# A change to a kernel

A Trainium2 kernel in raw Bass. Each change is traced through the code before it is run; then its result is given, and at the end why.

## The inputs

From the reference program:

~~~python
kernel_name = 'mk_conv_preact_d2_conv_nchw512_r4_0d3fc5'
~~~

The reference program's inputs, by name, type and shape:

~~~text
x: float32 [16, 128, 16, 16]
L0_conv_g_norm: float32 [128]
L0_conv_q_w1: float32 [128, 128]
L0_conv_q_dw: float32 [128, 1, 3, 3]
L0_conv_k_w1: float32 [128, 128]
L0_conv_k_dw: float32 [128, 1, 3, 3]
L0_conv_v_w1: float32 [128, 128]
L0_conv_v_dw: float32 [128, 1, 3, 3]
L0_conv_out_w: float32 [128, 128]
L0_conv_g_out: float32 [128]
L1_conv_w_qkv: float32 [384, 128]
L1_conv_w_dw: float32 [384, 1, 5, 5]
L1_conv_w_pw: float32 [384, 8, 1, 1]
L1_conv_w_proj: float32 [128, 256]
L1_conv_bn_gamma: float32 [128]
L1_conv_bn_beta: float32 [128]
L1_conv_bn_mean: float32 [128]
L1_conv_bn_var: float32 [128]
~~~

## The kernel

This version passes the check below. Parts that the changes do not touch are left out, as marked.

~~~python
from contextlib import ExitStack
import concourse.bass as bass
from concourse import mybir
F32 = mybir.dt.float32
F32R = mybir.dt.float32r
I32 = mybir.dt.int32
ALU = mybir.AluOpType
ACT = mybir.ActivationFunctionType
AX = mybir.AxisListType
P = 128
C = 128
B, HH, WW = 16, 16, 16
NPOS = HH * WW
PAIRS = B // 2
PC = 2 * NPOS
XL, XH = 4, 4
CG = 8
NG = 3 * C // CG
GT = C // CG
NQ = 4
QC = C // NQ
NS = NG // 2
TS = GT // 2
HC = C // 2
UC = NS * CG
US = 256
CHUNK = 8
NC = NS // CHUNK
XQ = 4
QN = B * HH // XQ
GR = (0, 0), (0, 1), (1, 0), (1, 1)
VARIANT = 1, 0, 0, 2
# ... lines 33 to 35 left out
K0, K1 = 3, 5
PITCH = 8
PAD = 16
FRONT1 = 11
X_BANKS = 0, 1, 3
SETS_AHEAD = 2
GN1 = ((0, 2, 8), (2, 5, 10), (5, 8, 13))
KV_AT = 320
TSLOTS = 4
EPS = 1e-5
ATT_EPS = 1e-15
RSQRT_MAGIC = 1595932665.0
N0, N1 = -0.703952253, 0.703952253 * 2.38924456
H0, H1, H2 = 0.375, -1.25, 1.875
def conv_blocks_kernel(nc, x, g_norm, q_w1, q_dw, k_w1, k_dw, v_w1, v_dw, out_w, g_out,
                       w_qkv, w_dw, w_pw, w_proj, bn_gamma, bn_beta, bn_mean, bn_var, out):
    ctx = ExitStack()
    with ctx:
        def sb(name, shape, dt=F32):
            return ctx.enter_context(nc.sbuf_tensor(name, shape, dt))
        def sem(name):
            return ctx.enter_context(nc.semaphore(name))
# ... lines 58 to 61 left out
        tband = sb("tband", [P, TSLOTS, K1 * 3 * QC])
# ... lines 63 to 70 left out
        rows0 = nc.dram_tensor("tap_rows0", (CG, n0), F32).ap()
        rows1 = nc.dram_tensor("tap_rows1", (CG, n1), F32).ap()
# ... lines 73 to 107 left out
        ring_a, ring_b, ring_c, ring_d, ring_e = (rings[:, n] for n in range(5))
# ... lines 109 to 113 left out
        with nc.sbuf_tensor("cin", [P, NC, XH, XQ, CHUNK, QN], F32) as cin:
# ... lines 115 to 119 left out
        cpos = [t[:, :].rearrange("p (i x c) -> p i x c", i=PAIRS, x=XL) for t in (cpos0, cpos1, cpos2)]
        banks = ctx.enter_context(nc.psum_tensor("bank", [P, 8, 512], F32))
        bank = [banks[:, n, :] for n in range(8)]
# ... lines 123 to 157 left out
        s_tb = sem("band_ready")
        s_da = sem("odd_quads_of_first_quarters")
        s_db = [sem(f"last_odd_quads_of_chunk{n}") for n in range(NC)]
        s_grp = sem("conv_sets_done")
        s_ce = sem("conv_banks_free")
# ... lines 163 to 192 left out
        s_qc1 = sem("b_q_channel_major")
# ... lines 194 to 202 left out
        def tile(t, xl):
            return t[:, xl * P:(xl + 1) * P]
        def image(t, b):
            return t.rearrange("p (n y b) -> p n y b", b=2, y=HH)[:, :, :, b]
        def image3(t, b):
            return t.rearrange("p (l h y b) -> p l h y b", l=XL, h=XH, b=2)[:, :, :, :, b]
        def natural(t):
            return t.rearrange("p (y h l) -> p l h y", h=XH, l=XL)
        def over_quarters(t):
            return t.unsqueeze(1).broadcast_to([P, NQ, QC])
        def by_quarter(t):
            return t.rearrange("p (h e) -> p h e", h=NQ)
        def quad(n):
            return slice(QC * n, QC * (n + 1))
        def heads_q(n):
            return cpos[0][:, :, :, quad(n)].rearrange("p i x (h d) -> p (i x) h d", d=HD0)
        def over_heads(t, n):
            return t[:, n].unsqueeze(3).broadcast_to([P, PAIRS * XL, 2, HD0])
        def half(n):
            return slice(HC * n, HC * (n + 1))
        def kv_sums(n):
            t = bank[6][:, KV_AT:KV_AT + 2 * (QC + 1)] if n < PAIRS else bank[4][:, 0:2 * (QC + 1)]
            return t.rearrange("p (b c) -> p b c", b=2)
        def unit(n):
            return banks[:, 2 * n:2 * n + 2, :].rearrange("p b n -> p (b n)").rearrange("p (l z) -> p l z", l=XL)
        def blocks(t):
            return t.rearrange("p (x c) -> p x c", c=QC)
        def odd_quads(queue, g, r, to, q, done):
            frm = to - 1 if r == 0 else (to + 1) % XH
            queue.dma_start(cin[quad(2 * g + r), :, to, q], cin[quad(2 * g + 1 - r), :, frm, q]).then_inc(done, 16)
        def both_odd_quads(queue, g, r, c):
            to, frm = (cin[quad(2 * g + n), c, :, XQ - 1] for n in (r, 1 - r))
            queue.dma_start(to[:, 1:4:2], frm[:, 2::-2] if r else frm[:, 0:3:2]).then_inc(s_db[c], 16)
        @block.sync
        def _(sp):
            for n in range(4):
                sp.dma_start(xin[:, n * 1024:(n + 1) * 1024].rearrange("p (b n) -> p b n", b=4),
                             x[4 * n:4 * n + 4].rearrange("b c h w -> c b (h w)")).then_inc(s_x[n], 16)
            sp.wait_ge(s_z0, 1)
            sp.dma_start(rows0, zrow0).then_inc(s_r0, 16)
            sp.wait_ge(s_z1, 1)
            sp.dma_start(rows1, zrow1).then_inc(s_r1, 16)
            def spread(rows, ks, done):
                size = NS * ks * PITCH
                for g in range(2):
                    for r in range(2):
                        for l in range(XL):
                            o = PAD + g * size + ks // 2 - 2 - l + 4 * (1 - r)
                            at = QC * (2 * g + r) + CG * l
                            sp.dma_start(taps[at:at + CG, 0:size], rows[:, o:o + size]).then_inc(done, 16)
            def odd_quads_of_block(b):
                for q in range(XQ - 1):
                    sp.wait_ge(s_cin, 2 * PAIRS * b + 4 * (q + 1))
                    for to in (1, 3):
                        for g, r in GR:
                            odd_quads(sp, g, r, to, q, s_da)
                sp.wait_ge(s_cin, 2 * PAIRS * (b + 1))
                for r in range(2):
                    both_odd_quads(sp, 0, r, 0)
                for c in range(1, NC):
                    for g, r in GR:
                        both_odd_quads(sp, g, r, c)
            sp.wait_ge(s_r0, 16)
            spread(rows0, K0, s_t0)
            odd_quads_of_block(0)
            sp.wait_ge(s_r1, 16)
            sp.wait_ge(s_tn, NS)
            spread(rows1, K1, s_t1)
            odd_quads_of_block(1)
            for i in range(PAIRS):
                for b in range(2):
                    sp.wait_ge(s_y, 2 * i + b + 1)
                    sp.dma_start(out[2 * i + b].rearrange("c h w -> c (h w)"),
                                 ring_b[:, i % 2, b * NPOS:(b + 1) * NPOS]).then_inc(s_out[i % 2], 16)
            for n in range(2):
                sp.wait_ge(s_out[n], 16 * PAIRS)
        @block.gpsimd
        def _(pool):
            g = nc.gpsimd
            links = [0]
            def link(ins):
                links[0] += 1
                ins.then_inc(s_pool, 1)
                pool.wait_ge(s_pool, links[0])
            g.memset(mean4[:, :], 1.0 / 4)
# ... lines 288 to 290 left out
            def block_diagonal(m, w):
                mw = m[:, :].rearrange("p (n w) -> p n w", w=w)
                link(g.affine_select(out=mw, in_=mw, compare_op=ALU.is_ge, fill=0.0, base=0,
                                     pattern=[[-w, P // w], [0, w]], channel_multiplier=1))
                return g.affine_select(out=mw, in_=mw, compare_op=ALU.is_ge, fill=0.0, base=w - 1,
                                       pattern=[[w, P // w], [0, w]], channel_multiplier=-1)
# ... lines 297 to 325 left out
            def band(n, ks, weight):
                if n >= TSLOTS:
                    pool.wait_ge(s_grp, n - TSLOTS + 1)
                src = taps[:, 0:NS * ks * PITCH].rearrange("p (s k n) -> p s k n", s=NS, k=ks)[:, n % NS]
                dst = tband[:, n % TSLOTS, 0:ks * 3 * QC].rearrange("p (k v z) -> p k v z", k=ks, v=3)[:, :, 0]
                g.tensor_tensor(out=dst.rearrange("p k (x o) -> p k x o", o=CG),
                                in0=src[:, :, 0:XL].unsqueeze(3).broadcast_to([P, ks, XL, CG]),
                                in1=weight.unsqueeze(1).unsqueeze(1).broadcast_to([P, ks, XL, CG]),
                                op=ALU.mult).then_inc(s_tn, 1)
            def band0(n):
                band(n, K0, mask_c[:, :])
            def band1(n):
                band(NS + n, K1, pw[:, n, :])
            def q_shift(n):
                pool.wait_ge(s_qm, n + 1)
                g.tensor_tensor(out=heads_q(n), in0=heads_q(n), in1=over_heads(qmax, n),
                                op=ALU.subtract).then_inc(s_qs, 1)
            def q_scale(n):
                pool.wait_ge(s_qr, n + 1)
                g.tensor_tensor(out=heads_q(n), in0=heads_q(n), in1=over_heads(qsum, n),
                                op=ALU.mult).then_inc(s_qn, 1)
# ... lines 347 to 356 left out
            def mask_v(i, ready, values=None):
                values = blocks(cpos[2][:, i].rearrange("p x c -> p (x c)")) if values is None else blocks(values)
                for b in range(2):
                    last = g.tensor_scalar(ring_v[:, i % 2, b, :, 0:QC], values, mask_b[:, b:b + 1], 1.0,
                                           ALU.mult, ALU.mult)
                last.then_inc(ready, 1)
            pool.wait_ge(s_ce, NS)
            for step in range(PAIRS + 4):
                if step < PAIRS:
# ... lines 366 to 370 left out
            for i in range(PAIRS):
                pool.wait_ge(s_vr, 2 * (i + 1))
                pool.wait_ge(s_cx, PAIRS) if i < 2 else pool.wait_ge(s_kv, i - 1)
                mask_v(i, s_v1, ring_b[:, i % 2, :])
                if i == 2:
# ... lines 376 to 379 left out
            for n in range(TSLOTS, NS):
                band1(n)
            pool.wait_ge(s_ce, 2 * NS)
            for i in range(1, PAIRS):
                pool.wait_ge(s_kv, PAIRS + i - 1)
                mask_v(i, s_v1)
        @block.scalar
        def _(act):
# ... lines 388 to 391 left out
            for t, w in enumerate((q_dw, k_dw, v_dw)):
                n = GT * K0 * K0
                act.dma_start(dwst0[:, t * n:(t + 1) * n].rearrange("c (g k) -> c g k", g=GT),
                              w.rearrange("(g c) a h w -> c g (a h w)", c=CG)).then_inc(s_dw, 16)
            act.dma_start(dwst1.rearrange("c (g k) -> c g k", g=NG),
                          w_dw.rearrange("(g c) a h w -> c g (a h w)", c=CG)).then_inc(s_dw, 16)
            act.dma_start(staging[:, 4 * C:7 * C].rearrange("p (t c) -> p t c", t=3),
                          w_qkv.rearrange("(t p) c -> p t c", t=3)).then_inc(s_w, 16)
# ... lines 400 to 408 left out
            a.mul(owt[:, :], bank[0][:, 3 * C:4 * C], 0.5).then_inc(s_wte, 1)
            def normed(n, src, dst):
                act.wait_ge(s_ln, n + 1)
                for xl in range(XL):
                    last = a.activation(tile(dst, xl), tile(src, xl), ACT.Identity,
                                        scale=ln_s[:, n % 2, xl:xl + 1], bias=ln_b[:, n % 2, xl:xl + 1])
                last.then_inc(s_nrm, 1)
            def xg(i):
                if i >= 2:
                    act.wait_ge(s_xgt, i - 1)
                for b in range(2 if i else 1):
                    n = 2 * i + b
                    last = a.activation(image3(ring_a[:, i % 2, :], b), natural(xin[:, n * NPOS:(n + 1) * NPOS]),
                                        ACT.Identity, scale=gn_s[:, n:n + 1], bias=gn_b[:, n:n + 1])
                last.then_inc(s_xg, 1)
            def front_normed(i):
                if i >= 2:
                    act.wait_ge(s_nrm_t, i - 1)
                normed(i, bank[X_BANKS[i % 3]][:, :], ring_b[:, i % 2, :])
            def xn(i):
                act.wait_ge(s_nrm_t, i + 1)
                if i >= 2:
                    act.wait_ge(s_qkv, 2 * (i - 1))
                a.copy(ring_c[:, i % 2, :], bank[2][:, :]).then_inc(s_xn, 1)
# ... lines 433 to 443 left out
            def last_odd_quads(b):
                act.wait_ge(s_cin, 2 * PAIRS * (b + 1))
                for r in range(2):
                    both_odd_quads(act, 1, r, 0)
            def edges(n, ks):
                act.wait_ge(s_tn, n + 1)
                dst = tband[:, n % TSLOTS, 0:ks * 3 * QC].rearrange("p (k v z) -> p k v z", k=ks, v=3)
                for e in range(2):
                    last = a.activation(dst[:, :, 1 + e], dst[:, :, 0], ACT.Copy, scale=row_edge[:, e:e + 1])
                last.then_inc(s_tb, 1)
            act.wait_ge(s_mask, 1)
            for n in range(TSLOTS):
                edges(n, K0)
            last_odd_quads(0)
# ... lines 458 to 462 left out
            for g in range(2):
                a.copy(pw[half(g), :, :].rearrange("p (t s) o -> p t s o", t=3),
                       bank[5][half(g), 0:3 * C].rearrange("p (s g t o) -> p g t s o", s=TS, g=2, t=3)[:, g])
            a.copy(wpt[:, :, :].rearrange("p t c -> p (t c)"), bank[6][:, 0:2 * C]).then_inc(s_wte, 1)
            def residual(i):
                for b in range(2):
                    last = a.copy(image3(xres[:, i, :], b),
                                  natural(xin[:, (2 * i + b) * NPOS:(2 * i + b + 1) * NPOS]))
                last.then_inc(s_xp, 1)
            act.wait_ge(s_r1, 16)
            for n in range(NS):
                if n >= TSLOTS:
                    edges(n, K0)
                if 4 <= n < 4 + PAIRS:
                    residual(n - 4)
                m = n - 9
                if m >= 0 and m % 2 == 0 and m // 2 < NQ:
                    act.wait_ge(s_qs, m // 2 + 1)
                    a.activation(heads_q(m // 2), heads_q(m // 2), ACT.Exp).then_inc(s_qe, 1)
            def k_exp(i):
                act.wait_ge(s_kn, i + 1)
                if i >= 2:
                    act.wait_ge(s_kt, i - 1)
                for b in range(2):
                    n = 2 * i + b
                    last = a.activation(image(ring_a[:, i % 2, :], b), image(bank[0][:, :], b), ACT.Exp,
                                        bias=kneg[:, n:n + 1], accum_out=ksum[:, n:n + 1])
                last.then_inc(s_ke, 1)
            def q_out(i):
                if i >= 2:
                    act.wait_ge(s_o, i - 1)
                a.copy(ring_b[:, i % 2, :], bank[1][:, :]).then_inc(s_qc, 1)
            def k_out(i):
                act.wait_ge(s_kt, i + 1)
                if i >= 2:
                    act.wait_ge(s_cx, i - 1)
                a.copy(ring_c[:, i % 2, :], bank[2][:, :]).then_inc(s_kp, 1)
            def tanh(i):
                act.wait_ge(s_o, i + 1)
                if i >= 2:
                    act.wait_ge(s_pr, i - 1)
                a.activation(ring_d[:, i % 2, :], bank[4][:, :], ACT.Tanh, scale=0.5).then_inc(s_th, 1)
            def z_normed(i):
                if i >= 2:
                    act.wait_ge(s_zt, i - 1)
                normed(PAIRS + i, bank[5 + i % 2][:, :], ring_e[:, i % 2, :])
            def xg1(i):
                act.wait_ge(s_gn, 3 + [i < i1 for i0, i1, _ in GN1].index(True))
                act.wait_ge(s_kt, PAIRS) if i < 2 else act.wait_ge(s_qkv, 2 * (PAIRS + i - 1))
                if i >= 2:
                    act.wait_ge(s_qp, i - 1)
                for b in range(2):
                    n = 2 * i + b
                    last = a.activation(image(ring_a[:, i % 2, :], b), image(xres[:, i, :], b),
                                        ACT.Identity, scale=gn_s[:, n:n + 1], bias=gn_b[:, n:n + 1])
                last.then_inc(s_xg1, 1)
            def front1(i):
                act.wait_ge(s_cx, PAIRS) if i < 2 else act.wait_ge(s_kv, i - 1)
                act.wait_ge(s_o, PAIRS) if i < 2 else act.wait_ge(s_v1, i - 1)
                for n in range(2):
                    act.wait_ge(s_cin, 2 * (PAIRS + i) + n + 1)
                    at = slice(n * PC // 2, (n + 1) * PC // 2)
                    ps = unit(n)
                    a.activation(ring_c[:, i % 2, at].rearrange("p (l c) -> p l c", l=XL),
                                 ps[:, :, HC:2 * HC], ACT.Relu)
                    a.copy(ring_b[:, i % 2, at].rearrange("p (l c) -> p l c", l=XL),
                           ps[:, :, 2 * HC:3 * HC]).then_inc(s_vr, 1)
            def raw_q_out(i):
                act.wait_ge(s_qp, i + 1)
                act.wait_ge(s_pr, PAIRS) if i < 2 else act.wait_ge(s_num, i - 1)
                a.activation(ring_d[:, i % 2, :].rearrange("p (b n y) -> p b n y", b=2, y=HH),
                             bank[4][:, :].rearrange("p (n y b) -> p b n y", b=2, y=HH), ACT.Relu).then_inc(s_q1, 1)
            def q_out1(n):
                act.wait_ge(s_qt1, n + 1)
                act.wait_ge(s_num, PAIRS + n - 1)
                a.activation(ring_d[:, n % 2, :].rearrange("p (b n y) -> p b n y", b=2, y=HH),
                             bank[3][:, :].rearrange("p (n y b) -> p b n y", b=2, y=HH), ACT.Relu).then_inc(s_qc1, 1)
            def half_out(i):
                act.wait_ge(s_ot, i + 1)
                a.copy(half0[:, i, :], bank[7][:, :]).then_inc(s_half, 1)
            for step in range(FRONT1 + PAIRS + 4):
                if 0 <= step - 3 < PAIRS:
                    tanh(step - 3)
                if 0 <= step - 1 < PAIRS:
                    q_out(step - 1)
                if 0 <= step - 5 < PAIRS:
                    z_normed(step - 5)
                if 0 <= step - 1 < PAIRS:
                    k_out(step - 1)
                if step < PAIRS:
                    k_exp(step)
                n = step - FRONT1
                if 0 <= n + 1 < PAIRS:
                    xg1(n + 1)
                if 0 <= n - 4 < PAIRS:
                    half_out(n - 4)
                if 0 <= n < PAIRS:
                    front1(n)
                    raw_q_out(n)
                if n == PAIRS - 1:
                    last_odd_quads(1)
                if 0 <= n - 4 < TSLOTS:
                    edges(NS + n - 4, K1)
            def k_relu(i):
                if i == 0:
                    act.wait_ge(s_ce, NS + 2 * TS)
                k = cpos[1][:, i].rearrange("p x c -> p (x c)")
                a.activation(k, k, ACT.Relu).then_inc(s_k1, 1)
            for n in range(TSLOTS, NS):
                edges(NS + n, K1)
                if n >= 2 * TS + TSLOTS:
                    k_relu(n - 2 * TS - TSLOTS)
            for i in range(PAIRS - TSLOTS, PAIRS):
                k_relu(i)
            for i in range(PAIRS):
                last = a.activation(xres[:, i, :], xres[:, i, :], ACT.Identity, bias=bn_bias[:, :])
            last.then_inc(s_xb, 1)
            def half1_out(i):
                act.wait_ge(s_ot, PAIRS + i + 1)
                if i >= 2:
                    act.wait_ge(s_fin, i - 1)
                a.copy(half1[:, i % 2, :], bank[7][:, :]).then_inc(s_half, 1)
            act.wait_ge(s_grp, 2 * NS)
            for step in range(PAIRS + 3):
                if 0 <= step - 2 < PAIRS:
# ... lines 588 to 591 left out
        def _(dve):
            v = nc.vector
            links = [0]
            def link(ins, meanwhile=None):
                links[0] += 1
                n = links[0]
                ins.then_inc(s_chain, 1)
                if meanwhile:
                    meanwhile.pop(0)()
                dve.wait_ge(s_chain, n)
            def rsqrt(dst, var, n, work=None):
                w, y, t = newt[:, 0, 0:n], newt[:, 1, 0:n], newt[:, 2, 0:n]
                link(v.tensor_scalar(w, var, EPS, None, ALU.add), work)
# ... lines 605 to 611 left out
                link(v.tensor_tensor(t, t, w, ALU.mult), work)
                link(v.scalar_tensor_tensor(out=dst, in0=t, scalar=N0 * H2, in1=y, op0=ALU.add, op1=ALU.mult), work)
            def tap_rows():
                dve.wait_ge(s_dw, 16 * 4)
                dve.wait_ge(s_zero, 1)
                rows = zrow0[:, PAD:PAD + NG * K0 * PITCH].rearrange("c (g s k n) -> c g s k n", g=2, s=NS, k=K0)
                src = dwst0.rearrange("c (s g k n) -> c g s k n", s=NS, g=2, k=K0)
                for g in range(2):
                    last = v.tensor_copy(rows[:, g, :, :, 0:K0], src[:, g, :, :, ::-1])
                last.then_inc(s_z0, 1)
                dve.wait_ge(s_zero, 2)
                rows = zrow1[:, PAD:PAD + NG * K1 * PITCH].rearrange("c (g t s k n) -> c g t s k n", g=2, t=3, s=TS,
                                                                    k=K1)
                src = dwst1.rearrange("c (s g t k n) -> c g t s k n", s=TS, g=2, t=3, k=K1)
                for g in range(2):
                    for t in range(3):
                        last = v.tensor_copy(rows[:, g, t, :, :, 0:K1], src[:, g, t, :, :, ::-1])
                last.then_inc(s_z1, 1)
            def small_masks():
# ... lines 631 to 638 left out
                for n in range(2):
                    v.tensor_copy(ring_v[:, n, :, :, QC], mask_b[:, :].unsqueeze(2).broadcast_to([P, 2, XL * NQ]))
                v.tensor_scalar(row_edge[:, :], row_edge[:, :], -1.0, 1.0, ALU.mult, ALU.add).then_inc(s_mask, 1)
            def fold_batchnorm():
                dve.wait_ge(s_w, 16 * 8)
                for t in range(3):
                    v.tensor_copy(pwrep[:, t], pwst[:, t, :].unsqueeze(1).broadcast_to([P, WW, CG]))
                rsqrt(bn_inv[:, :], vecs[:, 5:6], 1)
                link(v.tensor_tensor(bn_bias[:, :], bn_inv[:, :], vecs[:, 2:3], ALU.mult))
                v.tensor_scalar(wst[9].rearrange("p (g s e) -> p g s e", g=2, e=HD1),
                                wst[7].rearrange("p (s g e) -> p g s e", g=2, e=HD1), bn_bias[:, :], None, ALU.mult)
                v.tensor_scalar(wst[8], wst[8], bn_bias[:, :], None, ALU.mult).then_inc(s_bnw, 1)
                link(v.tensor_tensor(bn_inv[:, :], bn_bias[:, :], vecs[:, 4:5], ALU.mult))
                v.tensor_tensor(bn_bias[:, :], vecs[:, 3:4], bn_inv[:, :], ALU.subtract)
            def gn_aggregate(c, b0, n):
                for b in range(b0, b0 + n):
                    last = v.bn_aggr(gmv[:, b, :], gstats[:, b, :])
                last.then_inc(s_gnv, 1)
            def gn_variance(c, b0, n, ps):
                m, d = gtmp[:, 0, 0:n], gtmp[:, 1, 0:n]
                dve.wait_ge(s_gnp, 2 * c + 1)
                dve.wait_ge(s_gnv, 2 * c + 1)
                link(v.tensor_copy(m, ps[:, 0:n]))
                link(v.tensor_tensor(d, gmv[:, b0:b0 + n, 0], m, ALU.subtract))
                link(v.tensor_tensor(d, d, d, ALU.mult))
                v.tensor_tensor(gmv[:, b0:b0 + n, 1], gmv[:, b0:b0 + n, 1], d, ALU.add).then_inc(s_gnv, 1)
            def gn_scale(c, b0, n, ps, work=None):
                dve.wait_ge(s_gnp, 2 * c + 2)
                link(v.tensor_copy(gtmp[:, 2, 0:n], ps[:, B:B + n]))
                rsqrt(gn_s[:, b0:b0 + n], gtmp[:, 2, 0:n], n, work)
                v.scalar_tensor_tensor(out=gn_b[:, b0:b0 + n], in0=gtmp[:, 0, 0:n], scalar=-1.0,
                                       in1=gn_s[:, b0:b0 + n], op0=ALU.mult, op1=ALU.mult).then_inc(s_gn, 1)
            def tile_stats(n, src, xl):
                if xl == 0:
                    if n >= 1:
                        dve.wait_ge(s_lmv, n)
                    dve.wait_ge(s_xgt, n + 1) if n < PAIRS else dve.wait_ge(s_pr, n - PAIRS + 1)
                return v.bn_stats(lstats[:, xl, :], tile(src, xl))
            def moments(n, src, work, begun=0):
                for xl in range(begun, XL):
                    last = tile_stats(n, src, xl)
                link(last, work)
                if n >= 2:
                    dve.wait_ge(s_ln, n - 1)
                for xl in range(XL):
                    last = v.bn_aggr(lmv[:, xl, :], lstats[:, xl, :])
                link(last)
                v.tensor_scalar(lnw[:, n % 2, 0, :], lmv[:, :, 1], EPS, None, ALU.add)
                v.tensor_scalar(lnw[:, n % 2, 1, :], lmv[:, :, 0], -1.0, None, ALU.mult).then_inc(s_lmv, 1)
            def conv_in(n, i, ps):
                o = i % 2 * QN // 2
                v.transpose(cin[:, :, 2 * n, i // 2, :, o:o + QN // 2],
                            ps[:, :, 0:UC].rearrange("p l (s c) -> p s l c", c=CG)).then_inc(s_cin, 1)
            def x_stats(b0, b1):
                for b in range(b0, b1):
                    if b % 4 == 0:
                        dve.wait_ge(s_x[b // 4], 16)
                    last = v.bn_stats(gstats[:, b, :], xin[:, b * NPOS:(b + 1) * NPOS])
                return last
            link(x_stats(0, B // 2))
            gn_aggregate(0, 0, B // 2)
            gn_variance(0, 0, B // 2, bank[7])
            gn_scale(0, 0, B // 2, bank[7])
            dve.wait_ge(s_gn, 1)
            v.tensor_scalar(image3(ring_a[:, 0, :], 1), natural(xin[:, NPOS:2 * NPOS]), gn_s[:, 1:2], gn_b[:, 1:2],
                            ALU.mult, ALU.add).then_inc(s_xg0, 1)
            tap_rows()
            for step in range(PAIRS + 3):
                work = []
                if 0 <= step - 3 < PAIRS:
                    def convert(n, i=step - 3):
                        dve.wait_ge(s_qkv, 2 * i + n + 1)
                        conv_in(n, i, unit(2 + n))
                    work = [lambda n=n: convert(n) for n in range(2)]
                if step < PAIRS:
                    moments(step, bank[X_BANKS[step % 3]][:, :], None)
                for left in work:
                    left()
                if step == 0:
                    link(x_stats(B // 2, B))
                    gn_aggregate(1, B // 2, B // 2)
                if step == 1:
                    gn_variance(1, B // 2, B // 2, bank[7])
                if step == 2:
                    gn_scale(1, B // 2, B // 2, bank[7])
                    dve.wait_ge(s_ident, 1)
                    small_masks()
                    fold_batchnorm()
            def conv_out(n):
                dve.wait_ge(s_grp, n + 1)
                for q in range(2):
                    g = 2 * (n % TS) + q
                    last = v.transpose(cpos[n % NS // TS][:, :, :, g * CG:(g + 1) * CG],
                                       bank[2 * (n % 4) + q][:, 0:B * HH])
                last.then_inc(s_ce, 1)
            def q_max(n):
                dve.wait_ge(s_ce, 2 * n + 2)
                v.tensor_reduce(qmax[:, n], heads_q(n), op=ALU.max, axis=AX.X).then_inc(s_qm, 1)
            def q_sum(n):
                dve.wait_ge(s_qe, n + 1)
                link(v.tensor_reduce(qsum[:, n], heads_q(n), op=ALU.add, axis=AX.X))
                v.reciprocal(qsum[:, n], qsum[:, n]).then_inc(s_qr, 1)
            def k_max(i):
                dve.wait_ge(s_kq, i + 1)
                v.tensor_reduce(kneg[:, 2 * i:2 * i + 2],
                                bank[0][:, :].rearrange("p (n y b) -> p b n y", b=2, y=HH),
                                op=ALU.max, axis=AX.XY, negate=True).then_inc(s_kn, 1)
            dve.wait_ge(s_r0, 16)
            dve.wait_ge(s_r1, 16)
            for n in range(NS):
                conv_out(n)
                if n % 2 == 1 and n // 2 < NQ:
                    q_max(n // 2)
                m = n - 9
                if m >= 0 and m % 2 == 0 and m // 2 < NQ:
                    q_sum(m // 2)
            k_max(0)
            def ctx_mask(i):
                dve.wait_ge(s_ke, i + 1)
                link(v.reciprocal(krec[:, 2 * i:2 * i + 2], ksum[:, 2 * i:2 * i + 2]))
                dve.wait_ge(s_cx, i + 1)
                if i >= 2:
                    dve.wait_ge(s_o, i - 1)
                for b in range(2):
                    last = v.scalar_tensor_tensor(
                        out=by_quarter(ctxm[:, i % 2, b, 0:C]), in0=over_quarters(bank[3][:, b * QC:(b + 1) * QC]),
                        scalar=krec[:, 2 * i + b:2 * i + b + 1], in1=by_quarter(mask16[:, :]),
                        op0=ALU.mult, op1=ALU.mult)
                last.then_inc(s_cm, 1)
            def silu(i):
                dve.wait_ge(s_th, i + 1)
                v.scalar_tensor_tensor(out=ring_d[:, i % 2, :], in0=ring_d[:, i % 2, :], scalar=1.0,
                                       in1=bank[4][:, :], op0=ALU.add, op1=ALU.mult).then_inc(s_sl, 1)
            def x1(i):
                dve.wait_ge(s_zt, i + 1)
                dve.wait_ge(s_xp, i + 1)
                v.scalar_tensor_tensor(out=xres[:, i, :], in0=bank[7][:, :], scalar=vecs[:, 1:2],
                                       in1=xres[:, i, :], op0=ALU.mult, op1=ALU.add).then_inc(s_x1, 1)
            def x1_stats(i):
                dve.wait_ge(s_x1, i + 1)
                for b in range(2):
                    last = v.bn_stats(gstats[:, 2 * i + b, :], image(xres[:, i, :], b))
                for c, (i0, i1, _) in enumerate(GN1):
                    if i == i1 - 1:
                        link(last)
                        gn_aggregate(2 + c, 2 * i0, 2 * (i1 - i0))
            def kv_mask(n):
                dve.wait_ge(s_kv, n + 1)
                dve.wait_ge(s_o, PAIRS) if n < 2 else dve.wait_ge(s_num, n - 1)
                kv, size = kv_sums(n), [P, 2, NQ, QC]
                v.tensor_tensor(ctxm[:, n % 2, :, 0:C].rearrange("p b (h e) -> p b h e", h=NQ),
                                kv[:, :, 0:QC].unsqueeze(2).broadcast_to(size),
                                by_quarter(mask8[:, :]).unsqueeze(1).broadcast_to(size), ALU.mult)
                v.tensor_tensor(ctxm[:, n % 2, :, C:C + NH1],
                                mask8[:, :].rearrange("p (h d) -> p h d", d=HD1)[:, :, 0].unsqueeze(1).broadcast_to([P, 2, NH1]),
                                kv[:, :, QC:QC + 1].broadcast_to([P, 2, NH1]), ALU.mult).then_inc(s_kvm, 1)
            def attn_div(n):
                dve.wait_ge(s_num, n + 1)
                dve.wait_ge(s_zt, PAIRS) if n < 2 else dve.wait_ge(s_ot, n - 1)
                s = n % 2
                tiles = [bank[5 + b][:, 0:2 * (C + NH1)].rearrange("p (j c) -> p j c", j=2) for b in range(2)]
# ... lines 800 to 809 left out
            for step in range(FRONT1 + PAIRS + 1):
                work = []
                n = step - FRONT1
                if 0 <= step - 6 < PAIRS:
                    work.append(lambda: x1(step - 6))
                begun = 0
                for c, (i0, i1, at) in enumerate(GN1[:2]):
                    if step == at + 1 + (c == 0):
                        if 0 <= step - 4 < PAIRS:
                            begun = XL - 1
# ... lines 820 to 832 left out
                if 1 <= step < PAIRS:
                    k_max(step)
                for c, (i0, i1, at) in enumerate(GN1[:2]):
                    if step == at:
                        gn_variance(2 + c, 2 * i0, 2 * (i1 - i0), gn_sums[c])
                if 0 <= n < PAIRS:
# ... lines 839 to 844 left out
                if 0 <= n - 1 < PAIRS:
                    kv_mask(n - 1)
                i0, i1, at = GN1[2]
                if step == at:
                    gn_variance(4, 2 * i0, 2 * (i1 - i0), gn_sums[2])
                if step == at + 1:
                    gn_scale(4, 2 * i0, 2 * (i1 - i0), gn_sums[2])
                if 0 <= n - 1 < PAIRS:
                    attn_div(n - 1)
            for n in range(NS, 2 * NS):
                conv_out(n)
            dve.wait_ge(s_ce, 2 * NS)
            dve.wait_ge(s_kv, PAIRS - 1)
            for b in range(2):
                last = v.tensor_scalar(ring_v[:, 0, b, :, 0:QC], blocks(cpos[2][:, 0].rearrange("p x c -> p (x c)")),
                                       mask_b[:, b:b + 1], None, ALU.mult)
            last.then_inc(s_vfirst, 1)
            def y(i):
                dve.wait_ge(s_fin, i + 1)
                if i >= 2:
                    dve.wait_ge(s_out[i % 2], 32 * (i // 2))
                for b in range(2):
                    v.tensor_tensor(natural(ring_b[:, i % 2, b * NPOS:(b + 1) * NPOS]),
                                    bank[2][:, b * NPOS:(b + 1) * NPOS].rearrange("p (l h y) -> p l h y", l=XL, h=XH),
                                    image3(xres[:, i, :], b), ALU.add).then_inc(s_y, 1)
            dve.wait_ge(s_xb, 1)
            for step in range(PAIRS + 3):
                if 0 <= step - 3 < PAIRS:
                    y(step - 3)
                if 0 <= step - 1 < PAIRS:
                    attn_div(PAIRS + step - 1)
                if step < PAIRS:
                    kv_mask(PAIRS + step)
        @block.tensor
        def _(pe):
            t_ = nc.tensor
            def transposes(dst, src):
                for xl in range(XL):
                    last = t_.transpose(tile(dst, xl), src(xl), ident[:, :])
                return last
            def product(dst, stationary, moving, start=True, stop=True):
                return t_.matmul(dst, stationary, moving, start=start, stop=stop, skip_group_check=True)
            def gn_mean(c, k, b0, n, ps):
                pe.wait_ge(s_gnv, 2 * c + k + 1)
                product(ps[:, B * k:B * k + n], mean4[:, :], gmv[:, b0:b0 + n, k]).then_inc(s_gnp, 1)
            def units(n, rows, w, n0):
                for l in range(XL):
                    for g in range(2):
                        for r in range(2):
                            x = (XL * (2 * n + r) - 2 + l) % WW
                            at = x % XL * P + x // XL * QC
                            o = l % 2 * US
                            last = product(bank[n0 + 2 * n + l // 2][quad(2 * g + r), o:o + UC], rows[:, at:at + QC],
                                           w[:, :].rearrange("p (s g c) -> p g s c", g=2, c=CG)[:, g])
                return last
            pe.wait_ge(s_const, 1)
            for k in range(2):
                gn_mean(0, k, 0, B // 2, bank[7])
            pe.wait_ge(s_ident, 1)
            pe.wait_ge(s_w0, 16 * 5)
            for n in range(4):
                last = t_.transpose(tile(bank[0], n), wst[n], ident[:, :])
            last.then_inc(s_wt, 1)
            pe.wait_ge(s_wte, 1)
            def back(i):
                pe.wait_ge(s_nrm, i + 1)
                if i >= 1:
                    pe.wait_ge(s_xn, i)
                transposes(bank[2], lambda xl: tile(ring_b[:, i % 2, :], xl)).then_inc(s_nrm_t, 1)
            def front_units(i):
                pe.wait_ge(s_xn, i + 1)
                for n in range(2):
                    if i >= 1:
                        pe.wait_ge(s_cin, 2 * (i - 1) + n + 1)
                    if i == 0 and n == 1:
                        pe.wait_ge(s_gn, 2)
                    units(n, ring_c[:, i % 2, :], w0t, 4).then_inc(s_qkv, 1)
            for step in range(PAIRS + 3):
# ... lines 923 to 926 left out
                        pe.wait_ge(s_xg0, 1)
                    if i >= 3:
                        pe.wait_ge(s_nrm, i - 2)
                    transposes(bank[X_BANKS[i % 3]], lambda xl: tile(ring_a[:, i % 2, :], xl)).then_inc(s_xgt, 1)
                if step - 3 in (0, PAIRS - 2):
                    front_units(step - 3)
                if 0 <= step - 2 < PAIRS:
                    back(step - 2)
                if 0 <= step - 3 < PAIRS and step - 3 not in (0, PAIRS - 2):
                    front_units(step - 3)
                if step == 1:
                    gn_mean(1, 0, B // 2, B // 2, bank[7])
                if step == 2:
                    gn_mean(1, 1, B // 2, B // 2, bank[7])
            pe.wait_ge(s_nrm, PAIRS)
            pe.wait_ge(s_bnw, 1)
            pe.wait_ge(s_w, 16 * 8)
            pe.wait_ge(s_cin, 2 * PAIRS)
            for n in range(3):
                t_.transpose(tile(bank[4], n), wst[4 + n], ident[:, :])
            for n in range(3):
                product(tile(bank[5], n), pwrep[:, n].rearrange("p x c -> p (x c)"), ident[:, :])
            for n in range(2):
                last = t_.transpose(tile(bank[6], n), wst[9 - n], ident[:, :])
            last.then_inc(s_wt, 1)
            def conv(n, ks):
                s, band = n % NS, tband[:, n % TSLOTS, :]
                order = [ks // 2] + [k for k in range(ks) if k != ks // 2]
                pe.wait_ge(s_tb, n + 1)
                if s >= 4:
                    pe.wait_ge(s_ce, n - 3)
                if n == 0:
                    pe.wait_ge(s_da, (XQ - 1) * 16 * 8)
                if n == NS:
                    pe.wait_ge(s_da, 2 * (XQ - 1) * 16 * 8)
                if s % CHUNK == 0:
                    pe.wait_ge(s_db[s // CHUNK], (n // NS + 1) * 16 * 4)
                for k in order:
                    dy = k - ks // 2
                    lo, hi = max(0, -dy), min(HH, HH - dy)
                    for j in (0, 2, 1, 3):
                        o = (3 * k + VARIANT[j]) * QC
                        for g in range(2):
                            dst = bank[2 * (n % 4) + g][quad(j), 0:B * HH].rearrange("p (q i n) -> p q i n", q=XQ, i=2)
                            src = cin[half(g), s // CHUNK, j, :, s % CHUNK].rearrange("p q (i n) -> p q i n", i=2)
                            last = product(dst[:, :, :, 2 * lo:2 * hi], band[half(g), o:o + QC],
                                           src[:, :, :, 2 * (lo + dy):2 * (hi + dy)],
                                           start=k == order[0], stop=k == order[-1])
                last.then_inc(s_grp, 1)
            def kq_transpose(i):
                if i == 0:
                    pe.wait_ge(s_ce, NS - 3)
                    pe.wait_ge(s_qn, NQ)
                else:
                    pe.wait_ge(s_ke, i)
                    pe.wait_ge(s_qc, i)
                transposes(bank[0], lambda xl: cpos[1][:, i, xl])
                transposes(bank[1], lambda xl: cpos[0][:, i, xl]).then_inc(s_kq, 1)
            for n in range(NS):
                if n == 2:
                    pe.wait_ge(s_wte, 2)
                conv(n, K0)
            kq_transpose(0)
            def k_back(i):
                pe.wait_ge(s_ke, i + 1)
                if i == 0:
                    pe.wait_ge(s_ce, NS)
                if i >= 1:
                    pe.wait_ge(s_kp, i)
                transposes(bank[2], lambda xl: tile(ring_a[:, i % 2, :], xl)).then_inc(s_kt, 1)
            def context(i):
                pe.wait_ge(s_kp, i + 1)
                pe.wait_ge(s_vm, i + 1)
                if i >= 1:
                    pe.wait_ge(s_cm, i)
                for xl in range(XL):
                    for h in range(NQ):
                        last = product(bank[3][quad(h), 0:2 * QC], tile(ring_c[:, i % 2, :], xl)[:, quad(h)],
                                       ring_v[:, i % 2, :, xl * NQ + h, 0:QC], start=xl == 0, stop=xl == XL - 1)
                last.then_inc(s_cx, 1)
            def attend(i):
                pe.wait_ge(s_cm, i + 1)
                pe.wait_ge(s_qc, i + 1)
                if i >= 1:
                    pe.wait_ge(s_sl, i)
                for b in range(2):
                    last = product(image(bank[4][:, :], b), ctxm[:, i % 2, b, 0:C], image(ring_b[:, i % 2, :], b))
                last.then_inc(s_o, 1)
            def project(i):
                pe.wait_ge(s_sl, i + 1)
                if i >= 2:
                    pe.wait_ge(s_nrm, PAIRS + i - 1)
                for xl in range(XL):
                    last = product(tile(bank[5 + i % 2], xl), tile(ring_d[:, i % 2, :], xl), owt[:, :])
                last.then_inc(s_pr, 1)
            def z_transpose(i):
                pe.wait_ge(s_nrm, PAIRS + i + 1)
                if i >= 1:
                    pe.wait_ge(s_x1, i)
                transposes(bank[7], lambda xl: tile(ring_e[:, i % 2, :], xl)).then_inc(s_zt, 1)
            def qkv1(i):
                pe.wait_ge(s_xg1, i + 1)
                if i == 0:
                    pe.wait_ge(s_ke, PAIRS)
                    pe.wait_ge(s_qc, PAIRS)
                    pe.wait_ge(s_kp, PAIRS)
                    pe.wait_ge(s_cm, PAIRS)
                for n in range(2):
                    if i >= 1:
                        pe.wait_ge(s_vr, 2 * i - 1 + n)
                    units(n, ring_a[:, i % 2, :], w1t, 0).then_inc(s_qkv, 1)
            def raw_q(i):
                pe.wait_ge(s_q1, i) if i else pe.wait_ge(s_gn, 4)
                product(bank[4][:, :], w1q[:, :], ring_a[:, i % 2, :]).then_inc(s_qp, 1)
            def q_transpose1(i):
                if i == 0:
                    pe.wait_ge(s_ce, 2 * NS - 2)
                else:
                    pe.wait_ge(s_qc1, i)
                transposes(bank[3], lambda xl: cpos[0][:, i, xl]).then_inc(s_qt1, 1)
            def kv_product(n):
                if n < PAIRS:
                    pe.wait_ge(s_vr, 2 * (n + 1))
                else:
                    pe.wait_ge(s_k1, n - PAIRS + 1)
                if n == PAIRS:
                    pe.wait_ge(s_vfirst, 1)
                else:
                    pe.wait_ge(s_v1, n + 1 if n < PAIRS else n)
                if n == 0:
                    pe.wait_ge(s_nrm, 2 * PAIRS)
                else:
                    pe.wait_ge(s_kvm, n)
                if 1 <= n < PAIRS:
                    pe.wait_ge(s_div, n)
                if n == PAIRS:
                    pe.wait_ge(s_ce, 2 * NS)
                for x in range(2 * XL if n < PAIRS else XL):
                    for q in range(NQ):
                        if n < PAIRS:
                            rows, cols = half(q // 2), slice(x * HC + q % 2 * QC, x * HC + q % 2 * QC + QC)
                            k, values = ring_c[rows, n % 2, cols], ring_v[rows, n % 2, :, 2 * x + q % 2, :]
                        else:
                            k, values = cpos[1][:, n - PAIRS, x, quad(q)], ring_v[:, n % 2, :, x * NQ + q, :]
                        to = kv_sums(n).rearrange("p b c -> p (b c)")[quad(q)]
                        last = product(to, k, values, start=x == 0,
                                       stop=x == (2 * XL if n < PAIRS else XL) - 1)
                last.then_inc(s_kv, 1)
            def attend1(n):
                pe.wait_ge(s_kvm, n + 1)
                pe.wait_ge(s_q1, n + 1) if n < PAIRS else pe.wait_ge(s_qc1, n - PAIRS + 1)
                if n == 0:
                    pe.wait_ge(s_nrm, 2 * PAIRS)
                else:
                    pe.wait_ge(s_div, n)
                for b in range(2):
                    for j in range(2):
                        last = product(bank[5 + b][:, j * (C + NH1):(j + 1) * (C + NH1)],
                                       tile(ring_d[:, n % 2, :], 2 * b + j), ctxm[:, n % 2, b, :])
                last.then_inc(s_num, 1)
            def o_transpose(n):
                pe.wait_ge(s_div, n + 1)
                if n == 0:
                    pe.wait_ge(s_gn, 5)
                else:
                    pe.wait_ge(s_half, n)
                transposes(bank[7], lambda xl: tile(ring_e[:, n % 2, :], xl)).then_inc(s_ot, 1)
            def gn_of_block1(c, k):
                i0, i1, _ = GN1[c]
                if k == 0:
                    pe.wait_ge((s_ke, s_sl, s_x1)[c], PAIRS)
                gn_mean(2 + c, k, 2 * i0, 2 * (i1 - i0), gn_sums[c])
            for step in range(FRONT1 + PAIRS + 2):
                n = step - FRONT1
                if 0 <= step - 6 < PAIRS:
                    z_transpose(step - 6)
                if step == GN1[1][2] + 1:
                    gn_of_block1(1, 0)
                if 0 <= step - 4 < PAIRS:
                    project(step - 4)
                if step == GN1[1][2] + 1:
                    gn_of_block1(1, 1)
                if 0 <= step - 3 < PAIRS:
                    attend(step - 3)
                if 0 <= step - 2 < PAIRS:
                    context(step - 2)
                if 0 <= step - 1 < PAIRS:
                    k_back(step - 1)
                if 1 <= step < PAIRS:
                    kq_transpose(step)
                if step == GN1[0][2]:
                    gn_of_block1(0, 0)
                if step == GN1[0][2] + 1:
                    gn_of_block1(0, 1)
                if 0 <= n < PAIRS:
                    qkv1(n)
                if step == GN1[2][2] + 1:
                    gn_of_block1(2, 1)
                if 0 <= n - 1 < PAIRS:
                    kv_product(n - 1)
                if 0 <= n < PAIRS:
                    raw_q(n)
                if step == GN1[2][2]:
                    gn_of_block1(2, 0)
                if PAIRS <= n < PAIRS + SETS_AHEAD:
                    if n == PAIRS:
                        pe.wait_ge(s_vr, 2 * PAIRS)
                    conv(NS + n - PAIRS, K1)
                if n == 3:
                    attend1(n - 1)
                if 0 <= n - 3 < PAIRS:
                    o_transpose(n - 3)
                if 0 <= n - 1 < PAIRS and n != 3:
                    attend1(n - 1)
            o_transpose(PAIRS - 1)
            pe.wait_ge(s_half, PAIRS)
            for n in range(SETS_AHEAD, NS):
                conv(NS + n, K1)
            def final(i, half):
                if half == 1:
                    pe.wait_ge(s_half, PAIRS + i + 1)
                elif i >= 1:
                    pe.wait_ge(s_y, 2 * i)
                last = product(bank[2][:, :], wpt[:, half, :], half1[:, i % 2, :] if half else half0[:, i, :],
                               start=half == 0, stop=half == 1)
                if half == 1:
                    last.then_inc(s_fin, 1)
            for step in range(PAIRS + 3):
                if 0 <= step - 3 < PAIRS:
                    if step > 3:
                        final(step - 3, 0)
                    final(step - 3, 1)
                if 0 <= step - 2 < PAIRS:
                    o_transpose(PAIRS + step - 2)
                if step < PAIRS:
                    q_transpose1(step)
                if step == 0:
                    final(0, 0)
                if 0 <= step - 1 < PAIRS:
                    attend1(PAIRS + step - 1)
                if step < PAIRS:
                    kv_product(PAIRS + step)
_INS = ["x", "L0_conv_g_norm", "L0_conv_q_w1", "L0_conv_q_dw", "L0_conv_k_w1", "L0_conv_k_dw", "L0_conv_v_w1",
        "L0_conv_v_dw", "L0_conv_out_w", "L0_conv_g_out", "L1_conv_w_qkv", "L1_conv_w_dw", "L1_conv_w_pw",
        "L1_conv_w_proj", "L1_conv_bn_gamma", "L1_conv_bn_beta", "L1_conv_bn_mean", "L1_conv_bn_var"]
def kernel(**inputs):
    import numpy as _np
    import concourse.bacc as _bacc
    from concourse import mybir as _mybir
    from concourse.bass_utils import run_bass_kernel_spmd as _run
    nc = _bacc.Bacc("TRN2", target_bir_lowering=False, num_devices=1)
    arrays, args = {}, []
    for name in _INS:
        a = _np.ascontiguousarray(inputs[name])
        arrays[f"in_{name}_dram"] = a
        args.append(nc.dram_tensor(f"in_{name}_dram", a.shape, _mybir.dt.from_np(a.dtype), kind="ExternalInput").ap())
    shape = inputs["x"].shape
    args.append(nc.dram_tensor("out_dram", shape, _mybir.dt.float32, kind="ExternalOutput").ap())
# ... lines 1185 to 1188 left out
~~~

## The check

Each version is built for the chip and then run in the instruction-level simulator with its race detector on. The run must end, and the outputs must be finite and agree with the reference within bounds. A version can fail by a data race, a semaphore race, a deadlock, NaN or inf, wrong values, a read of memory that it has not written, or a refusal by the build. The simulator fills memory that was never written with NaN and refuses most reads of bytes that still belong to an earlier tile.

## Change 1, to the kernel above

~~~diff
--- before.py
+++ after.py
@@ -535,8 +535,12 @@
             def q_out1(n):
                 act.wait_ge(s_qt1, n + 1)
                 act.wait_ge(s_num, PAIRS + n - 1)
-                a.activation(ring_d[:, n % 2, :].rearrange("p (b n y) -> p b n y", b=2, y=HH),
-                             bank[3][:, :].rearrange("p (n y b) -> p b n y", b=2, y=HH), ACT.Relu).then_inc(s_qc1, 1)
+                to = ring_d[:, n % 2, :].rearrange("p (b l h y) -> p b l h y", b=2, l=XL, h=XH)
+                frm = bank[3][:, :].rearrange("p (l h y b) -> p b l h y", l=XL, h=XH, b=2)
+                for b in range(2):
+                    a.activation(to[:, b, :, 0:2], frm[:, b, :, 0:2], ACT.Relu)
+                    last = a.activation(to[:, b, :, 2:4], frm[:, b, :, 3:1:-1], ACT.Relu)
+                last.then_inc(s_qc1, 1)
             def half_out(i):
                 act.wait_ge(s_ot, i + 1)
                 a.copy(half0[:, i, :], bank[7][:, :]).then_inc(s_half, 1)
@@ -726,10 +730,15 @@
                     fold_batchnorm()
             def conv_out(n):
                 dve.wait_ge(s_grp, n + 1)
-                for q in range(2):
+                for q in range(2 if n < NS else 0):
                     g = 2 * (n % TS) + q
                     last = v.transpose(cpos[n % NS // TS][:, :, :, g * CG:(g + 1) * CG],
                                        bank[2 * (n % 4) + q][:, 0:B * HH])
+                for q in range(2 if n >= NS else 0):
+                    g = 2 * (n % TS) + q
+                    for x in range(2):
+                        last = v.transpose(cpos[n % NS // TS][half(x), :, :, g * CG:(g + 1) * CG],
+                                           bank[2 * (n // 2 % 4) + q][half(n % 2), x * B * HH:(x + 1) * B * HH])
                 last.then_inc(s_ce, 1)
             def q_max(n):
                 dve.wait_ge(s_ce, 2 * n + 2)
@@ -877,6 +886,7 @@
                     kv_mask(PAIRS + step)
         @block.tensor
         def _(pe):
+            print('PE')
             t_ = nc.tensor
             def transposes(dst, src):
                 for xl in range(XL):
@@ -957,8 +967,6 @@
                     pe.wait_ge(s_ce, n - 3)
                 if n == 0:
                     pe.wait_ge(s_da, (XQ - 1) * 16 * 8)
-                if n == NS:
-                    pe.wait_ge(s_da, 2 * (XQ - 1) * 16 * 8)
                 if s % CHUNK == 0:
                     pe.wait_ge(s_db[s // CHUNK], (n // NS + 1) * 16 * 4)
                 for k in order:
@@ -973,6 +981,34 @@
                                            src[:, :, :, 2 * (lo + dy):2 * (hi + dy)],
                                            start=k == order[0], stop=k == order[-1])
                 last.then_inc(s_grp, 1)
+            def conv_two_sets(m):
+                order = [K1 // 2] + [k for k in range(K1) if k != K1 // 2]
+                pe.wait_ge(s_tb, NS + 2 * m + 2)
+                if m >= 4:
+                    pe.wait_ge(s_ce, NS + 2 * (m - 3))
+                if m == 0:
+                    pe.wait_ge(s_da, 2 * (XQ - 1) * 16 * 8)
+                c = 2 * m // CHUNK
+                if 2 * m % CHUNK == 0:
+                    pe.wait_ge(s_db[c], 2 * 16 * 4)
+                for k in order:
+                    dy = k - K1 // 2
+                    lo, hi = max(0, -dy), min(HH, HH - dy)
+                    for variant, x0, x1 in ((0, 1, 3), (1, 0, 1), (2, 3, 4)):
+                        at = (3 * k + variant) * QC
+                        for h in range(2):
+                            s = 2 * m + h
+                            for g in range(2):
+                                o = B * HH * (variant == 2)
+                                dst = bank[2 * (m % 4) + g][quad(2 * h + (variant == 0)), o:o + (x1 - x0) * B * HH]
+                                src = cin[half(g), c, x0:x1, :, s % CHUNK].rearrange("p x q (i n) -> p (x q) i n", i=2)
+                                last = product(dst.rearrange("p (x i n) -> p x i n", i=2, n=QN // 2)[:, :, :, 2 * lo:2 * hi],
+                                               tband[half(g), s % TSLOTS, at:at + QC],
+                                               src[:, :, :, 2 * (lo + dy):2 * (hi + dy)],
+                                               start=k == order[0], stop=k == order[-1])
+                            if k == order[-1] and variant == 2:
+                                last.then_inc(s_grp, 1)
+                print('PAIR',m,last.ins.name if hasattr(last,'ins') else dir(last))
             def kq_transpose(i):
                 if i == 0:
                     pe.wait_ge(s_ce, NS - 3)
@@ -1131,7 +1167,7 @@
                 if PAIRS <= n < PAIRS + SETS_AHEAD:
                     if n == PAIRS:
                         pe.wait_ge(s_vr, 2 * PAIRS)
-                    conv(NS + n - PAIRS, K1)
+                    conv_two_sets(n - PAIRS)
                 if n == 3:
                     attend1(n - 1)
                 if 0 <= n - 3 < PAIRS:
@@ -1140,8 +1176,8 @@
                     attend1(n - 1)
             o_transpose(PAIRS - 1)
             pe.wait_ge(s_half, PAIRS)
-            for n in range(SETS_AHEAD, NS):
-                conv(NS + n, K1)
+            for m in range(SETS_AHEAD, TS):
+                conv_two_sets(m)
             def final(i, half):
                 if half == 1:
                     pe.wait_ge(s_half, PAIRS + i + 1)
~~~

### Trace

1. The hunks, in diff order.
 - `q_out1` (ScalarE): one Relu from `bank[3]` to `ring_d` becomes four, with h reversed for 2..3. One `s_qc1` increment remains.
 - `conv_out` (VectorE): for n >= NS, four transposes from `bank[2 * (n // 2 % 4) + q][half(n % 2), ...]` into `cpos[...][half(x)]`. One `s_ce` increment per n.
 - Tensor block: a `print`.
 - `conv`: the `s_da` wait for n == NS goes.
 - New `conv_two_sets(m)`: waits on `s_tb`, `s_ce`, `s_da`, `s_db`; reads `cin` and `tband`; writes two banks; increments `s_grp` per set.
 - The early call becomes `conv_two_sets(n - PAIRS)`.
 - The late loop becomes `for m in range(SETS_AHEAD, TS)`.

2. Constants. C = 128 and CG = 8, so NG = 48, GT = 16, NS = 24 and TS = 8. NQ = 4, QC = 32, HC = 64, QN = 64, CHUNK = 8, NC = 3, PAIRS = 8, TSLOTS = 4 and SETS_AHEAD = 2. `cpos[n % NS // TS]` takes indices 0..2, which agrees with 24/8.

3. `q_out1`. With `frm` as p b l h y, `frm[:, b, :, 0:2]` and `3:1:-1` select h = 0,1 and then 3,2, into h = 0,1 and 2,3. Each operand has shape [128, 4, 2, 16], fp32, PSUM to SBUF, which ScalarE may do. Does one increment cover four activations? It sits on the last one, and the Trainium skill's PSUM page calls ScalarE's queue strict FIFO. The waits on `s_qt1` and `s_num` are unchanged.

4. Is that reversal consistent with `conv_out`? In the new layout, set h of a pair fills half h: quad 2h+1 takes x = 1 in columns 0..255 and x = 2 in 256..511; quad 2h takes x = 0 in 0..255 and x = 3 in 256..511. For x = 0 the transpose fills output half 0 with positions 0,1; for x = 1 it fills half 1 with 3,2. Input is [64, 256] and output [64, 8, 4, 8], also 256 columns. The swap of 3 and 2 is undone in `q_out1`, while the k and v sums use the same order for both. The layout closes.

5. Bank addresses. For n = 24, n // 2 % 4 = 0; for 25, also 0; for 26, 13 % 4 = 1. `conv_two_sets(0)` writes banks 0,1 and m = 1 writes 2,3, so they agree. At m = 4 the wait is `s_ce` >= 26, meaning sets 24 and 25 have left banks 0,1.

6. First entry into the banks. Before m = 0 the tensor queue waits `s_vr` >= 16, after ScalarE's reads of banks 0..3. Before m = 2 it has waited `s_half` >= 8 (bank 7) and, in the last `o_transpose`, `s_div` (banks 5,6). Bank 4 was passed through `s_q1` in `attend1`. Nothing is exposed there.

7. Does VectorE read bank 0 while TensorE still writes it? The h = 0 increment precedes the last two h = 1 matmuls. VectorE then reads partitions 0..63 while TensorE writes quads 2,3, at partitions 64..127. The skill's PSUM page measures different quadrants of one bank as running clean. The bytes differ as well.

8. Input waits. m = 0 waits `s_da` >= 2*3*16*8 = 768, the same number that the removed line held. Chunk starts are m = 0, 4, 8 with `s_db[c]` >= 128, both blocks. `s_tb` >= 26 + 2m covers both sets, and slots s % 4 are 0,1 and then 2,3. A band for set n waits `s_grp` >= n - 3, an earlier pair, so the first pairs do not wait on themselves. The `src` view [64, (x q), 2, 32] merges, since the x stride is XQ times the q stride, and matches `dst`.

9. Accumulation in quad 2h. Variants 1 and 2 both write bank 2*(m % 4)+g, quad 2h, at columns 0..255 and 256..511. For k = 2, the first in order, variant 1 issues with start True and sets its bits; variant 2 then issues with start True in the same bank and quadrant. Does the second start spare columns 0..255? The PSUM page says that a first matmul clears the written bits of the whole 2 KiB bank on the quadrants it touches. So at k = 0 variant 1 finds clear bits and overwrites columns in rows 2..15, dropping the centre tap; rows 0,1 are overwritten by later taps. Variant 2 keeps its bits. The x = 0 results would be finite and wrong, with no error raised. Whether the run lives to compare them depends on the counts below.

10. The number of pairs. Early calls: n = 8 and 9, with the step range ending at FRONT1 + PAIRS + 1 = 20, thus n up to 9, giving m = 0 and 1. The late loop is `range(2, 8)`, m = 2..7. Eight pairs are sixteen sets; block 1 has 24 sets, which is twelve pairs. Does any other code issue sets 16..23 of block 1? `conv` is now called only for n < NS with K0. None does.

11. Following `s_grp`: 24 from block 0 plus 16 gives 40 at most. VectorE's `for n in range(NS, 2 * NS): conv_out(n)` waits `s_grp` >= n + 1; n = 39 passes at 40, and n = 40 needs 41. `s_ce` therefore ends at 40.

12. Can other queues release it? TensorE goes on to `q_transpose1(0)`, which waits `s_ce` >= 2*24 - 2 = 46 and stops at 40. GpSimd's `band1(20)` is n = 44 and needs `s_grp` >= 41, so it stops. ScalarE's `edges` at 44 then lacks `s_tn`, and its later `s_grp` >= 48 is out of reach. SyncE waits `s_y`, which VectorE's `y` never reaches. All five stand on counts that no instruction still able to run raises.

13. The prints run while building. The fallback `dir(last)` shows that `last.ins` is guarded; `.name` on it is not settled by the printed lines. The prints emit no instruction.

14. Weighing. The missing four pairs stop the run on every schedule. The lost centre tap would show only in outputs that are never written. No unordered access was found before the stop. The forecast is a deadlock, first at VectorE's `conv_out(40)` and TensorE's `q_transpose1(0)`.

Verdict before the run: it deadlocks (chance of passing: 2 in 100).

### Result

The version deadlocked.

~~~text
DeadlockException: Deadlock detected!
simulate(): machine quiescent with 45 timeline(s) still parked — deadlock:
  core 0 I-1392: parked on SemWait { wait: SyncWait { sync_type: semaphore, id: 136, ant_name: Some("inner_band_ready"), wait_mode: sem_ge_imm, wait_value: Some(45), wait_reg: None }, receive_overhead_ns: 8 }
  core 0 I-172: parked on SemWait { wait: SyncWait { sync_type: semaphore, id: 181, ant_name: Some("y_natural"), wait_mode: sem_ge_imm, wait_value: Some(1), wait_reg: None }, receive_overhead_ns: 0 }
  core 0 I-2481: parked on SemWait { wait: SyncWait { sync_type: semaphore, id: 142, ant_name: Some("conv_sets_done"), wait_mode: sem_ge_imm, wait_value: Some(41), wait_reg: None }, receive_overhead_ns: 7 }
[cut]
~~~

## Trying a fix

Steps 10 to 12 found it: `range(SETS_AHEAD, TS)` leaves `conv_sets_done` at 40 against 41; 45 on `inner_band_ready` is likely `edges(44)`, 1 on `y_natural` likely the store. The list is cut. NS // 2 pairs are needed; step 9's second start must go too.

~~~diff
--- before.py
+++ after.py
@@ -1006,5 +1006,5 @@
                                                tband[half(g), s % TSLOTS, at:at + QC],
                                                src[:, :, :, 2 * (lo + dy):2 * (hi + dy)],
-                                               start=k == order[0], stop=k == order[-1])
+                                               start=k == order[0] and variant != 2, stop=k == order[-1])
                             if k == order[-1] and variant == 2:
                                 last.then_inc(s_grp, 1)
@@ -1177,5 +1177,5 @@
             o_transpose(PAIRS - 1)
             pe.wait_ge(s_half, PAIRS)
-            for m in range(SETS_AHEAD, TS):
+            for m in range(SETS_AHEAD, NS // 2):
                 conv_two_sets(m)
             def final(i, half):
~~~

Twelve pairs raise `s_grp` and `s_ce` to 48, so waits for 41, 46 and 48 can pass; bands stay two pairs behind. Variant 1 clears each lower quadrant's bits before variant 2 overwrites its own columns, so the centre taps survive. Pair 9 is the last in banks 2 and 3, and 46 covers it. Remaining risks are the half-height transposes across quadrants and VectorE reading one half of a bank while TensorE writes the other. Chance of passing: 83 in 100.

The patched version passed the check.

The run confirms the two hunks together: twelve pairs finish, and the outputs agree with the reference. It does not prove the `variant != 2` hunk alone, since no run had only the loop bound corrected; the patched version was not run on a chip. The patch cures the fault, adds no wait and keeps all of the paired layout. The two `print` calls remain at build time.

## Why change 1 failed

The deciding rule is the code's own counting: a `wait_ge` needs its semaphore to reach the value it names, and no remaining instruction raised the count. Before the change, the two early calls and the 22 of `range(SETS_AHEAD, NS)`, one set per call, supplied all 24 sets of block 1. A chip would hang too: the Trainium skill's hang page lists unsatisfiable semaphore waits as a cause of kernel hangs. That is not run.

The second start, which the deadlock hid, rests on step 9's rule from the PSUM page. Before the change, each quadrant of a bank held a single column group per set, so its one start had no other sum to disturb.

The trace in hindsight. The trace's forecast was right. Steps 10 to 12 decided it, and the message bears out their counts.

Step 7 is false in a detail: "TensorE writes quads 2,3, at partitions 64..127". The two matmuls left after the h = 0 increment are variant 2, whose `quad(2 * h + (variant == 0))` is quad 2, partitions 64..95. Its conclusion stands.

Step 9's second fault, variant 2's start clearing variant 1's bits, was not shown by the failing run, which stopped before any output was written. The patched version does not have it: `and variant != 2` leaves a single start per bank and quadrant in each pair. Step 13's doubt is settled: the build completed.

To carry over. When a loop is changed to handle two items per call, recount its bound in the new unit and check that the final semaphore total still meets the largest wait on every consuming queue. Where two column groups of one bank and quadrant accumulate together, check also that no start is issued there while the other group's sum has begun and is not yet complete.
